# A change to a kernel

A Trainium2 kernel in raw Bass. Each change is traced through the code before it is run; then its result is given, and at the end why.

## The inputs

From the reference program:

~~~python
kernel_name = 'mk_adaln_ffn_d1_seqx_r2_1dd338'
~~~

The reference program's inputs, by name, type and shape:

~~~text
x: float32 [4, 1024, 512]
cond_512: float32 [4, 256]
L0_cond_W: float32 [1536, 512]
L0_cond_b: float32 [512]
L0_ffn_w1: float32 [2048, 512]
L0_ffn_b1: float32 [2048]
L0_ffn_w2: float32 [512, 2048]
L0_ffn_b2: float32 [512]
~~~

## The kernel

This version passes the check below. Parts that the changes do not touch are left out, as marked.

~~~python
from contextlib import ExitStack
import concourse.bass as bass
from concourse import mybir
ALU = mybir.AluOpType
ACT = mybir.ActivationFunctionType
AX = mybir.AxisListType
F32 = mybir.dt.float32
F32R = mybir.dt.float32r
BF16 = mybir.dt.bfloat16
I32 = mybir.dt.int32
I16 = mybir.dt.int16
I8 = mybir.dt.int8
U8 = mybir.dt.uint8
P = 128
TB = 512
EPS = 1e-8
LOWEST = -3.0e38
INT_EDGE = 2.0 ** 31
BANKS = 8
CONDB_AT, B1_AT = 64, 128
def adaln_quantized_ffn(nc, x, cond, cond_w, cond_b, w1, b1, w2, b2, out):
    B, S, D = x.shape
    C = cond.shape[1]
    F = w1.shape[0]
    T = B * S
    NB = T // TB
    KD = D // P
    FT = F // P
    TJ = TB // P
    KC = 2 * KD
    CK = C // P
    Q = P // 4
    SLOTS = NB // 2
    FQ = FT // 4
    WC = 4 * D
# ... lines 36 to 43 stand in the diff
    spill = nc.dram_tensor("hidden_spill", [SLOTS, P, HB], F32, kind="Internal").ap()
    with ExitStack() as ctx:
        def sb(name, shape, dt=F32, stack=ctx):
            return stack.enter_context(nc.sbuf_tensor(name, shape, dt))
        def sem(name):
            return ctx.enter_context(nc.semaphore(name))
        ident = sb("ident", [P, P])
        ident_bf = sb("ident_bf", [P, P], BF16)
        ones_col = sb("ones_col", [P, 1])
        fold = sb("fold", [P, B])
        condb_col = sb("condb_col", [P, KD])
        b1_col = sb("b1_col", [P, FT])
        xsum = sb("xsum", [P, NB * KD])
        raw_max = sb("raw_max", [P, NB * KD])
        bias1 = sb("bias1", [P, KD, B])
        bias1_inv = sb("bias1_inv", [P, KD, B])
        top1 = sb("top1", [P, B, KD])
        col = sb("col", [P, 1])
        s_in = sb("s_in", [P, 1])
        s_in_inv = sb("s_in_inv", [P, 1])
        wmax = sb("wmax", [P, 2, 4])
        winv = sb("winv", [P, 2, 4])
        sw1 = sb("sw1", [P, FT])
        sw2 = sb("sw2", [P, KD])
        s1 = sb("s1", [P, FT])
        s1_inv = sb("s1_inv", [P, FT])
        qb1 = sb("qb1", [P, FT])
        qb1_t = sb("qb1_t", [P, FT])
        qb1_i = sb("qb1_i", [P, FT], I32)
        hmax = sb("hmax", [P, FT])
        htop = sb("htop", [P, FT])
        s_h = sb("s_h", [P, 1])
        s_h_inv = sb("s_h_inv", [P, 1])
        s_quant = sb("s_quant", [P, FT])
        s2_b = sb("s2_b", [P, D])
        b2_b = sb("b2_b", [P, D])
        steps = sb("steps", [P, 2, 4, TB], I16)
        w1_t = sb("w1_t", [P, FT, KD, P], BF16)
        w2_t = sb("w2_t", [P, FT, D], BF16)
# ... lines 83 to 99 stand in the diff
        b1_rows = rows[0:FT, C + P:C + 2 * P]
        bias_in = rows[:, 0:(KD + CK) * Q].rearrange("p (k q) -> p k q", q=Q)
        act_q = pool_r[:, :].bitcast(BF16)
        x_res = pool_r
        w_in = pool_q[:, :].rearrange("p (b c) -> p b c", b=2)
        hid_q = [w1_t[:, :, :, :].rearrange("p f k q -> p f (k q)"),
                 pool_q[:, :].bitcast(BF16).rearrange("p (f t) -> p f t", t=TB)]
        bias_parts = steps[:, 0, 0:2, :].bitcast(F32).rearrange("p a b -> p (a b)")
        diag = steps[:, 1, 3, :].bitcast(F32)[:, 0:P]
        b2_tmp = steps[:, 1, 0:2, :].bitcast(F32).rearrange("p a b -> p (a b)")
# ... lines 110 to 117 stand in the diff
        rows_landed = sem("rows_landed")
        b2_landed = sem("b2_landed")
        w_landed = [sem("w_landed0"), sem("w_landed1")]
        zeroed = sem("zeroed")
        ident_ready = sem("ident_ready")
        dve_step = sem("dve_step")
        cols_turned = sem("cols_turned")
        cw_hi_ready = sem("cw_hi_ready")
        cw_lo_ready = sem("cw_lo_ready")
        x_turned = sem("x_turned")
        hi_ready = sem("hi_ready")
        lo_ready = sem("lo_ready")
        rel_done = sem("rel_done")
        rel_taken = sem("rel_taken")
        winv_ready = sem("winv_ready")
# ... lines 133 to 139 stand in the diff
        parts_ready = sem("parts_ready")
        top_ready = sem("top_ready")
        top_spread = sem("top_spread")
        last_peaked = sem("last_peaked")
        last_taken = sem("last_taken")
        s_in_ready = sem("s_in_ready")
        act_steps_ready = sem("act_steps_ready")
# ... lines 147 to 150 left out
        sw2_copied = sem("sw2_copied")
# ... lines 152 to 155 left out
        xres_landed = [sem("xres_landed0"), sem("xres_landed1")]
# ... lines 157 to 160 left out
        y_done = sem("y_done")
        y_taken = sem("y_taken")
        sums_ready = sem("sums_ready")
        stored = [sem("stored0"), sem("stored1")]
        last_pieces = [(j, bank[TJ + j], slice(0, D)) for j in range(TJ - 1)]
        last_pieces += [(TJ - 1, bank[BANKS - 1], slice(0, D // 2)), (TJ - 1, bank[0], slice(D // 2, D))]
        block = ctx.enter_context(nc.Block())
# ... lines 168 to 176 stand in the diff
                if chunks is w1_chunks:
                    dst = dst.rearrange("p (j d) -> p j d", j=4)
                    src = src.rearrange("a p j d -> (a p) j d")
# ... lines 180 to 228 stand in the diff
                    sp.wait_ge(spilled[par], 16 + 16 * FQ * it)
                    for q in range(FQ):
                        sp.wait_ge(h_taken, BANKS + FT * n + 4 * (q + 1))
                        sp.dma_start(
                            spill[bass.ds(n, 1), :, q * 4 * TB:(q + 1) * 4 * TB].rearrange("a p c -> (a p) c"),
                            hidden[:, bass.ds(n * HB + q * 4 * TB, 4 * TB)]).then_inc(spilled[par], 16)
# ... lines 235 to 241 stand in the diff
                sp.wait_ge(reloaded[par], 16 + 16 * FQ * it)
                for q in range(FQ):
                    sp.wait_ge(hid_ready, 2 + FQ * n + q + 1)
                    sp.dma_start(
                        hidden[:, bass.ds(n * HB + q * 4 * TB, 4 * TB)],
                        spill[bass.ds(n, 1), :, q * 4 * TB:(q + 1) * 4 * TB].rearrange("a p c -> (a p) c")
# ... lines 248 to 255 stand in the diff
                for par in range(2):
                    n = 2 * it + par
# ... lines 258 to 272 stand in the diff
            sp.wait_ge(stored[1], 16 * (SLOTS - 1 + len(last_pieces)))
        @block.gpsimd
        def _(pool):
            pool.memset(ident[:, :], 0.0).then_inc(zeroed, 1)
            pool.memset(ident_bf[:, :], 0.0).then_inc(zeroed, 1)
            pool.wait_ge(zeroed, 2)
# ... lines 279 to 338 stand in the diff
                               start=(k < 4), stop=(k >= KC - 4))
# ... lines 340 to 346 stand in the diff
                mm = pe.matmul(XT[3][:, k * B:(k + 1) * B], bias_parts[:, k * P:(k + 1) * P], fold[:, :],
# ... lines 348 to 366 stand in the diff
            def product1(n, ft):
                pe.wait_ge(h_taken, FT * n + ft + 1)
                for k in range(KD):
                    mm = pe.matmul(bank[ft % BANKS][:, :], w1_t[:, ft, k, :],
                                   act_q[:, bass.ds(n * (KD * TB) + k * TB, TB)],
                                   start=(k == 0), stop=(k == KD - 1))
                mm.then_inc(h_done, 1)
            pe.wait_ge(h_taken, BANKS)
# ... lines 375 to 381 stand in the diff
            for k in range(1, KD):
                pe.wait_ge(first_act_ready, k + 2)
                for ft in range(BANKS):
                    mm = pe.matmul(bank[ft][:, :], w1_t[:, ft, k, :], act_q[:, k * TB:(k + 1) * TB],
                                   start=False, stop=(k == KD - 1))
                    if k == KD - 1:
                        mm.then_inc(h_done, 1)
            for ft in range(BANKS, FT):
                product1(0, ft)
            for blocks in ((1, SLOTS), (SLOTS, NB)):
                with pe.Fori(*blocks) as n:
                    pe.wait_ge(act_q_ready, 1 + n + 1)
# ... lines 394 to 400 stand in the diff
            pe.sem_inc(y_done, 1)
            def product2(n, par, tiles, first=False):
                for ft in range(FT):
                    if first and 0 < ft < 4:
                        pe.wait_ge(first_hid_ready, ft + 2)
                    elif not (first and ft == 0) and ft % 4 == 0:
                        pe.wait_ge(hid_ready, 2 + FQ * n + ft // 4 + 1)
                    for j in tiles:
                        if first and ft == 0 and j % 2 == 0:
                            pe.wait_ge(first_hid_ready, j // 2 + 1)
                        mm = pe.matmul(bank[TJ * par + j][:, :], hid_q[par][:, ft, j * P:(j + 1) * P],
                                       w2_t[:, ft, :], start=(ft == 0), stop=(ft == FT - 1))
                mm.then_inc(y_done, 1)
            for n in range(2):
                pe.wait_ge(y_taken, n + 1)
                product2(n, n, range(TJ), first=(n == 0))
            with pe.Fori(1, NB // 2 - 1) as it:
                for par in range(2):
                    pe.wait_ge(y_taken, 2 * it + par + 1)
                    product2(2 * it + par, par, range(TJ))
            pe.wait_ge(y_taken, NB - 2 + 1)
            product2(NB - 2, 0, range(TJ))
            pe.wait_ge(y_taken, NB - 1 + 1)
            for i, (j, y_bank, cols) in enumerate(last_pieces):
                if i == TJ:
                    pe.wait_ge(y_taken, NB + 1)
                for ft in range(FT):
                    if i == 0 and ft % 4 == 0:
                        pe.wait_ge(hid_ready, 2 + FQ * (NB - 1) + ft // 4 + 1)
                    mm = pe.matmul(y_bank[:, cols], hid_q[1][:, ft, j * P:(j + 1) * P], w2_t[:, ft, cols],
                                   start=(ft == 0), stop=(ft == FT - 1))
# ... lines 432 to 476 stand in the diff
                for k in range(KD):
                    ins = act.activation(act_steps[:, k * TB:(k + 1) * TB],
                                         raw[:, bass.ds((n * KD + k) * TB, TB)], ACT.Identity,
                                         scale=s_in_inv[:, 0:1], bias=bias1_inv[:, k, bass.ds(b, 1)])
                ins.then_inc(act_steps_ready, 1)
                act.wait_ge(act_steps_ready, SLOTS + 1 + n + 1)
                act.activation(act_q[:, bass.ds(n * (KD * TB), KD * TB)], act_steps, ACT.Copy
                               ).then_inc(act_q_ready, 1)
            quantize_act(1, 0)
            with act.Fori(1, B) as b:
                for par in range(2):
                    quantize_act(2 * b + par, b)
            def quantize_hidden(n, slot, q):
                act.wait_ge(hid_ready, FQ * n + q + 1)
                for f in range(4):
                    ft = 4 * q + f
                    ins = act.activation(steps[:, q % 2, f, :], hidden[:, bass.ds(slot * HB + ft * TB, TB)],
                                         ACT.Copy, scale=s_quant[:, ft:ft + 1])
                ins.then_inc(steps_ready, 1)
            act.wait_ge(s_h_ready, 1)
            act.activation(s_quant[:, :], s1[:, :], ACT.Copy, scale=s_h_inv[:, 0:1]).then_inc(s_quant_ready, 1)
            act.wait_ge(s_quant_ready, 1)
            act.sem_inc(steps_ready, 1)
# ... lines 500 to 503 left out
            with act.Fori(2, SLOTS) as slot:
                for q in range(FQ):
                    quantize_hidden(slot, slot, q)
            with act.Fori(0, SLOTS // 2) as it:
                for par in range(2):
                    slot = 2 * it + par
                    act.wait_ge(reloaded[par], 16 + 16 * FQ * (it + 1))
                    for q in range(FQ):
                        quantize_hidden(SLOTS + slot, slot, q)
        @block.vector
        def _(dve):
            done = [0]
            def step(ins):
                done[0] += 1
                ins.then_inc(dve_step, 1)
                dve.wait_ge(dve_step, done[0])
            def mark(ins):
# ... lines 521 to 610 stand in the diff
                                      ).then_inc(mean_ready, 1)
# ... lines 612 to 625 stand in the diff
                all_tops = XT[0][:, 0:P]
                step(dve.tensor_scalar(all_tops, all_tops, 1.0 / 255.0, EPS / 255.0, ALU.mult, ALU.max,
# ... lines 628 to 634 stand in the diff
            for i, (k, cols) in enumerate([(0, slice(0, HALF)), (0, slice(HALF, TB))]
                                          + [(k, slice(0, TB)) for k in range(1, KD)]):
                at = slice(k * TB + cols.start, k * TB + cols.stop)
                step(dve.tensor_scalar(steps[:, 1, k, cols], raw[:, at], bias1[:, k, 0:1],
                                       s_in_inv[:, 0:1], ALU.add, ALU.mult))
                dve.tensor_scalar(act_q[:, at], steps[:, 1, k, cols], 0.0, 255.0,
                                  ALU.max, ALU.min).then_inc(first_act_ready, 1)
                if i == 0:
                    dve.wait_ge(last_taken, 1)
                    dve.sem_inc(h_taken, BANKS)
                if i == 1:
                    dve.tensor_scalar(bias1_inv[:, :, :], bias1[:, :, :], s_in_inv[:, 0:1], None, ALU.mult
                                      ).then_inc(s_in_ready, 1)
            dve.sem_inc(act_steps_ready, 1)
            def rounded(value, as_int, kept):
                step(dve.tensor_copy(as_int, value))
                step(dve.tensor_scalar(kept, value, -INT_EDGE, INT_EDGE, ALU.max, ALU.min))
                step(dve.tensor_tensor(value, value, kept, ALU.subtract))
                step(dve.tensor_tensor(value, value, as_int, ALU.add))
            step(dve.tensor_scalar(s1[:, :], sw1[:, :], s_in[:, 0:1], None, ALU.mult))
# ... lines 655 to 657 left out
            def take_h(n, slot, spill_wait):
                if spill_wait is None:
                    dve.wait_ge(act_steps_ready, 1 + SLOTS * slot)
                else:
                    dve.wait_ge(*spill_wait)
                dve.wait_ge(h_taken, BANKS + FT * n)
                for ft in range(FT):
                    dve.wait_ge(h_done, FT * n + ft + 1)
                    dve.tensor_scalar(hidden[:, bass.ds(slot * HB + ft * TB, TB)], bank[ft % BANKS][:, :],
                                      qb1[:, ft:ft + 1], hmax[:, ft:ft + 1], ALU.add, ALU.max,
                                      accum_out=hmax[:, ft:ft + 1]).then_inc(h_taken, 1)
# ... lines 669 to 671 left out
            dve.wait_ge(sw2_copied, 1)
            step(dve.reciprocal(b2_tmp, s2_b[:, :]))
            step(dve.tensor_tensor(b2_b[:, :], b2_b[:, :], b2_tmp, ALU.mult))
            with dve.Fori(0, SLOTS // 2) as it:
                for par in range(2):
                    slot = 2 * it + par
                    take_h(SLOTS + slot, slot, (spilled[par], 16 + 16 * FQ * (it + 1)))
            dve.wait_ge(h_taken, BANKS + FT * NB)
# ... lines 680 to 682 left out
            dve.sem_inc(s_h_ready, 1)
            dve.sem_inc(hid_ready, 2)
# ... lines 685 to 691 left out
            def finish_last():
                for i, (j, y_bank, cols) in enumerate(last_pieces):
# ... lines 694 to 696 left out
                    dve.tensor_tensor(xs, xs, y, ALU.add).then_inc(y_taken, 1)
            def finish(n, par, slot, landed, casts=()):
                xs = [x_res[:, bass.ds(slot * WC + j * D, D)] for j in range(TJ)]
                ys = [bank[TJ * par + j][:, :] for j in range(TJ)]
                dve.wait_ge(xres_landed[par], landed)
                for j in range(TJ):
                    dve.tensor_tensor(xs[j], xs[j], b2_b[:, :], ALU.add).then_inc(sums_ready, 1)
                dve.wait_ge(y_done, n + 2)
                for j in range(TJ):
                    dve.tensor_tensor(ys[j], ys[j], s2_b[:, :], ALU.mult).then_inc(sums_ready, 1)
                for q in casts:
                    cast_hidden(n + 2, q, par)
                for j in range(TJ):
                    dve.wait_ge(sums_ready, 2 * TJ * n + TJ + j + 1)
                    ins = dve.tensor_tensor(xs[j], xs[j], ys[j], ALU.add)
                ins.then_inc(y_taken, 1)
            dve.sem_inc(y_taken, 1)
# ... lines 714 to 719 left out
            dve.sem_inc(hid_ready, 1)
# ... lines 721 to 725 left out
            dve.sem_inc(y_taken, 1)
# ... lines 727 to 739 left out
            dve.wait_ge(xres_landed[1], 16 * SLOTS)
# ... lines 741 to 743 left out
            dve.wait_ge(dve_step, x_summed)
# ... lines 745 to 766 left out
~~~

## The check

Each version is built for the chip and then run in the instruction-level simulator with its race detector on. The run must end, and the outputs must be finite and agree with the reference within bounds. A version can fail by a data race, a semaphore race, a deadlock, NaN or inf, wrong values, a read of memory that it has not written, or a refusal by the build. The simulator fills memory that was never written with NaN and refuses most reads of bytes that still belong to an earlier tile. The race detector takes semaphore waits and drains, with what follows from them, as order. Queue order serves between TensorE's matmuls and transposes, except in the row-tile case below; on another engine it does not order a compute instruction's write after an earlier compute instruction's read, whatever the distance. It also counts as data races, when nothing orders them, two engines on one PSUM bank and 32-partition quadrant, reads included; two matmuls from different row tiles of one tiling mode into one bank and quadrant; and two Pool instructions in which different Q7 cores both read or both write the same 16 partitions, the cores being counted from each operand's start partition. A wait on an engine's compute instruction covers its earlier compute instructions. Most reads of SBUF or PSUM bytes last written under another tensor's name are refused, padding included.

## Change 1, to the kernel above

~~~diff
--- before.py
+++ after.py
@@ -36,8 +36,14 @@
     HALF = TB // 2
     HB = FT * TB
     assert S == 2 * TB and D == TB and F == WC and NB == 2 * B == 2 * KD and NB % 4 == 0
-    x_blocks = x.rearrange("b s d -> (b s) d").rearrange("(n p j) d -> n p (j d)", p=P, j=TJ)
-    out_blocks = out.rearrange("b s d -> (b s) d").rearrange("(n p j) d -> n p (j d)", p=P, j=TJ)
+    R = 32
+    CG = P // R
+    TQ = TB // R
+    assert CG == KD
+    x_blocks = x.rearrange("b s d -> (b s) d").rearrange("(n j p) d -> n p j d", p=P, j=TJ)
+    x_squares = x.rearrange("b s d -> (b s) d").rearrange("(n q i) (c e) -> n c i q e", q=TQ, i=R, c=CG)
+    out_blocks = out.rearrange("b s d -> (b s) d").rearrange("(n j p) d -> n p j d", p=P, j=TJ)
+    cw_turned = cond_w.rearrange("(g p k) o -> g p k o", p=P, k=KD)
     cw_rows = cond_w.rearrange("(k p) o -> p k o", p=P)
     w1_chunks = w1.rearrange("(c j p) d -> c p j d", p=P, j=4)
     w2_chunks = w2.rearrange("(c p) f -> c p f", p=P)
@@ -83,17 +89,19 @@
         pool_r = sb("pool_r", [P, NB * 1024])
         pool_q = sb("pool_q", [P, 2 * WC])
         with ExitStack() as first:
-            x_in = sb("x_in", [P, 2, TJ, D], F32, first)
+            x_in = sb("x_in", [P, 2, TJ * D], F32, first)
             x_hi = sb("x_hi", [P, 2, KD, TB], F32R, first)
             x_lo = sb("x_lo", [P, 2, KD, TB], F32R, first)
             cw_hi = sb("cw_hi", [P, KD, D], F32R, first)
             cw_lo = sb("cw_lo", [P, KD, D], F32R, first)
         hidden = sb("hidden", [P, SLOTS * HB])
         raw = hidden[:, 2 * HB:4 * HB]
+        x_t = raw[:, (NB - 1) * KD * TB:NB * KD * TB].rearrange("p (k t) -> p k t", k=KD)
         cw_in = pool_r[:, 0:KD * D].rearrange("p (k o) -> p k o", k=KD)
         cw_rest = pool_r[:, KD * D:3 * KD * D].rearrange("p (k o) -> p k o", k=KC)
         w_steps = pool_r[:, 3 * KD * D:3 * KD * D + WC // 4].bitcast(I8)
-        w_bf = pool_r[:, 3 * KD * D + WC // 4:3 * KD * D + WC // 4 + WC // 2].bitcast(BF16)
+        w_bf = [pool_r[:, 3 * KD * D + WC // 4:3 * KD * D + WC // 4 + WC // 2].bitcast(BF16),
+                pool_r[:, WC // 2:WC].bitcast(BF16)]
         rows = pool_r[:, 15 * WC // 4:4 * WC]
         cond_rows = rows[0:B, 0:C].rearrange("b (k p) -> b k p", k=CK)
         condb_rows = rows[0:KD, C:C + P]
@@ -110,8 +118,8 @@
         steps_u8 = steps[:, :, :, :].bitcast(U8).rearrange("p a b t -> p (a b t)")
         bank = [ctx.enter_context(nc.psum_tensor(f"bank{i}", [P, 512], F32)) for i in range(BANKS)]
         XT = bank[0:4]
-        REL = bank[4:6]
-        x0_landed = sem("x0_landed")
+        REL = bank[4:8]
+        x0_landed = [sem(f"x0_landed{j}") for j in range(TJ)]
         x_landed = [sem("x_landed0"), sem("x_landed1")]
         cw_landed = [sem(f"cw_landed{k}") for k in range(KD)]
         rest_landed = sem("rest_landed")
@@ -133,7 +141,7 @@
         sw_ready = sem("sw_ready")
         w_steps_ready = sem("w_steps_ready")
         w_bf_ready = sem("w_bf_ready")
-        w_turned = sem("w_turned")
+        w_turned = [sem("w_turned0"), sem("w_turned1")]
         cols_taken = sem("cols_taken")
         mean_ready = sem("mean_ready")
         bias_done = sem("bias_done")
@@ -168,9 +176,9 @@
         @block.sync
         def _(sp):
             def load_x(n, par):
-                sp.dma_start(x_in[:, par, :, :].rearrange("p j d -> p (j d)"),
-                             x_blocks[bass.ds(n, 1), :, :].rearrange("a p c -> (a p) c")
-                             ).then_inc(x_landed[par], 16)
+                for c in range(CG):
+                    sp.dma_start(x_in[c * R:(c + 1) * R, par, :].rearrange("i (q e) -> i q e", q=TQ),
+                                 x_squares[n, c, :, :, :]).then_inc(x_landed[par], 16)
             def load_w(chunks, n, par):
                 dst = w_in[:, par, :]
                 src = chunks[bass.ds(n, 1)]
@@ -180,49 +188,40 @@
                 else:
                     src = src.rearrange("a p f -> (a p) f")
                 sp.dma_start(dst, src).then_inc(w_landed[par], 16)
-            def load_half(h, landed):
-                half = slice(h * TJ // 2, (h + 1) * TJ // 2)
-                sp.dma_start(x_in[:, 0, half, :].rearrange("p j d -> p (j d)"),
-                             x_blocks[0, :, half.start * D:half.stop * D]).then_inc(landed, 16)
-            def load_cw(chunks):
-                for k in chunks:
-                    sp.dma_start(cw_in[:, k, :], cw_rows[:, k, :]).then_inc(cw_landed[k], 16)
-            load_half(0, x0_landed)
-            load_cw(range(KD // 2))
-            load_half(1, x_landed[0])
-            sp.dma_start(cond_rows, cond.rearrange("b (k p) -> b k p", p=P)).then_inc(rows_landed, 16)
-            sp.dma_start(condb_rows, cond_b.rearrange("(k p) -> k p", p=P)).then_inc(rows_landed, 16)
-            sp.dma_start(b1_rows, b1.rearrange("(k p) -> k p", p=P)).then_inc(rows_landed, 16)
-            load_cw(range(KD // 2, KD))
-            load_x(1, 1)
+            for j in range(TJ):
+                sp.dma_start(x_in[:, 0, j * D:(j + 1) * D], x_blocks[0, :, j, :]).then_inc(x0_landed[j], 16)
+            sp.dma_start(x_in[:, 1, :].rearrange("p (j d) -> p j d", d=D), x_blocks[1]).then_inc(x_landed[1], 16)
             load_w(w1_chunks, 0, 0)
-            load_w(w1_chunks, 1, 1)
             for par in range(2):
                 sp.sem_inc(spilled[par], 16)
                 sp.sem_inc(reloaded[par], 16)
             def turn_w(n):
-                sp.wait_ge(w_bf_ready, 1 + n + 1)
+                sp.wait_ge(w_bf_ready, n + 1)
                 if n < KD:
                     dst = w1_t[:, 4 * n:4 * n + 4, :, :].rearrange("p f k q -> p (f k) q")
                 else:
                     dst = w2_t[:, :, (n - KD) * P:(n - KD + 1) * P]
-                sp.dma_start_transpose(dst, w_bf).then_inc(w_turned, 16)
-            for n in range(2):
-                sp.wait_ge(x_turned, KD * (n + 1))
-                load_x(n + 2, n)
-                sp.wait_ge(w_steps_ready, 4 * (n + 1))
-                load_w(w1_chunks, n + 2, n)
-                if n == 1:
-                    sp.dma_start(cw_rest, cw_rows[:, KD:3 * KD, :]).then_inc(rest_landed, 16)
+                sp.dma_start_transpose(dst, w_bf[n % 2]).then_inc(w_turned[n % 2], 16)
+            sp.wait_ge(x_turned, KD)
+            load_x(2, 0)
+            load_w(w1_chunks, 1, 1)
+            for n in range(NB):
+                if n + 3 < NB:
+                    sp.wait_ge(x_turned, KD * (n + 2))
+                    load_x(n + 3, (n + 1) % 2)
+                if n + 2 < NB:
+                    sp.wait_ge(w_steps_ready, 4 * (n + 1))
+                    if n + 2 < KD:
+                        load_w(w1_chunks, n + 2, n % 2)
+                    else:
+                        load_w(w2_chunks, n + 2 - KD, n % 2)
+                turn_w(n)
+                if n == 2:
+                    sp.dma_start(cw_rest[:, 0:KD, :], cw_turned[1]).then_inc(rest_landed, 16)
+                if n == 3:
+                    sp.dma_start(cw_rest[:, KD:KC, :], cw_rows[:, 2 * KD:3 * KD, :]).then_inc(rest_landed, 16)
+                if n == 5:
                     sp.dma_start(b2_b[:, :], b2.partition_broadcast(P)).then_inc(b2_landed, 16)
-                turn_w(n)
-            for n in range(2, NB):
-                if n + 2 < NB:
-                    sp.wait_ge(x_turned, KD * (n + 1))
-                    load_x(n + 2, n % 2)
-                    sp.wait_ge(w_steps_ready, 4 * (n + 1))
-                    load_w(w2_chunks, n - 2, n % 2)
-                turn_w(n)
             with sp.Fori(0, SLOTS // 2) as it:
                 for par in range(2):
                     n = 2 * it + par
@@ -235,7 +234,8 @@
             for i in range(SLOTS):
                 sp.wait_ge(h_done, FT * (2 * i + 2))
                 sp.wait_ge(xres_landed[i % 2], 16 * (i // 2))
-                sp.dma_start(x_res[:, i * WC:(i + 1) * WC], x_blocks[i + SLOTS]).then_inc(xres_landed[i % 2], 16)
+                sp.dma_start(x_res[:, i * WC:(i + 1) * WC].rearrange("p (j d) -> p j d", d=D), x_blocks[i + SLOTS]
+                             ).then_inc(xres_landed[i % 2], 16)
             for par in range(2):
                 sp.wait_ge(spilled[par], 16 + 16 * FQ * SLOTS // 2)
             def reload(n, it, par):
@@ -248,8 +248,9 @@
                     ).then_inc(reloaded[par], 16)
             def store(n, slot, blk, par):
                 sp.wait_ge(y_taken, 2 + n + 1)
-                sp.dma_start(out_blocks[bass.ds(blk, 1), :, :].rearrange("a p c -> (a p) c"),
-                             x_res[:, bass.ds(slot * WC, WC)]).then_inc(stored[par], 16)
+                sp.dma_start(out_blocks[bass.ds(blk, 1), :, :, :].rearrange("a p j d -> (a p) j d"),
+                             x_res[:, bass.ds(slot * WC, WC)].rearrange("p (j d) -> p j d", d=D)
+                             ).then_inc(stored[par], 16)
             with sp.Fori(0, SLOTS // 2) as it:
                 for par in range(2):
                     reload(2 * it + par, it, par)
@@ -258,15 +259,15 @@
                     store(n, n, n + SLOTS, par)
                     sp.wait_ge(stored[par], 16 * (it + 1))
                     sp.wait_ge(xres_landed[par], 16 * (SLOTS // 2 + it))
-                    sp.dma_start(x_res[:, bass.ds(n * WC, WC)],
-                                 x_blocks[bass.ds(n, 1), :, :].rearrange("a p c -> (a p) c")
+                    sp.dma_start(x_res[:, bass.ds(n * WC, WC)].rearrange("p (j d) -> p j d", d=D),
+                                 x_blocks[bass.ds(n, 1), :, :, :].rearrange("a p j d -> (a p) j d")
                                  ).then_inc(xres_landed[par], 16)
             for n in range(SLOTS - 1):
                 store(n + SLOTS, n, n, n % 2)
             n = SLOTS - 1
             for i, (j, _, cols) in enumerate(last_pieces):
                 sp.wait_ge(y_taken, 2 + NB - 1 + i + 1)
-                sp.dma_start(out_blocks[n, :, j * D + cols.start:j * D + cols.stop],
+                sp.dma_start(out_blocks[n, :, j, cols],
                              x_res[:, n * WC + j * D + cols.start:n * WC + j * D + cols.stop]
                              ).then_inc(stored[1], 16)
             sp.wait_ge(stored[0], 16 * SLOTS)
@@ -279,60 +280,81 @@
             for m in (ident, ident_bf):
                 pool.affine_select(out=m[:, :], in_=m[:, :], compare_op=ALU.not_equal, fill=1.0, base=0,
                                    pattern=[[-1, P]], channel_multiplier=1).then_inc(ident_ready, 1)
+            for n in range(2, NB):
+                for k in range(KD):
+                    pool.wait_ge(hi_ready, KD * n + k + 1)
+                    pool.tensor_tensor(x_lo[:, n % 2, k, :], x_t[:, k, :], x_hi[:, n % 2, k, :].bitcast(F32),
+                                       ALU.subtract).then_inc(lo_ready, 1)
         @block.tensor
         def _(pe):
             pe.wait_ge(ident_ready, 2)
             def keep_warm(products, moving, free_bank):
                 for _ in range(products):
                     pe.matmul(free_bank[:, 0:moving.shape[-1]], ident_bf[:, :], moving, start=True, stop=True)
-            def turn_x(n, it, par):
-                pe.wait_ge(x_landed[par], 16 * (it + 1))
-                for k in range(KD):
-                    pe.wait_ge(lo_ready, KD * (n - 1) + k + 1)
-                    for j in range(TJ):
-                        mm = pe.transpose(XT[k][:, j * P:(j + 1) * P], x_in[:, par, j, k * P:(k + 1) * P],
-                                          ident[:, :])
-                    mm.then_inc(x_turned, 1)
-            def relation(n, par, ot):
-                pe.wait_ge(rel_taken, KD * n + ot + 1)
+            def turned_by_pe(n, j, k):
+                return pe.transpose(XT[k][:, j * P:(j + 1) * P],
+                                    x_in[:, n, j * D:(j + 1) * D].rearrange("p (r k) -> p k r", k=KD)[:, k, :],
+                                    ident[:, :])
+            def product(n, k, ot, w, v):
+                return pe.matmul(REL[ot][:, :], w[:, k, ot * P:(ot + 1) * P], v[:, n % 2, k, :],
+                                 start=(k == 0 and w is cw_hi and v is x_hi),
+                                 stop=(k == KD - 1 and w is cw_lo))
+            def relation(n, ot):
+                pe.wait_ge(rel_taken, KD * (n - 1) + ot + 1)
                 for k in range(KD):
                     if ot == 0:
                         pe.wait_ge(lo_ready, KD * n + k + 1)
-                        pe.wait_ge(cw_lo_ready, k + 1)
-                    for m, (w, v) in enumerate(((cw_hi, x_hi), (cw_hi, x_lo), (cw_lo, x_hi))):
-                        mm = pe.matmul(REL[ot % 2][:, :], w[:, k, ot * P:(ot + 1) * P], v[:, par, k, :],
-                                       start=(k == 0 and m == 0), stop=(k == KD - 1 and m == 2))
+                    for w, v in ((cw_hi, x_hi), (cw_hi, x_lo), (cw_lo, x_hi)):
+                        mm = product(n, k, ot, w, v)
                 mm.then_inc(rel_done, 1)
-            for h, landed in enumerate((x0_landed, x_landed[0])):
-                keep_warm((20, 9)[h], ident_bf[:, :], REL[0])
-                pe.wait_ge(landed, 16)
+            keep_warm(26, ident_bf[:, :], REL[0])
+            for j in range(TJ):
+                pe.wait_ge(x0_landed[j], 16)
                 for k in range(KD):
-                    for j in range(h * TJ // 2, (h + 1) * TJ // 2):
-                        mm = pe.transpose(XT[k][:, j * P:(j + 1) * P], x_in[:, 0, j, k * P:(k + 1) * P],
-                                          ident[:, :])
-                    if h == 1:
+                    mm = turned_by_pe(0, j, k)
+                    if j == TJ - 1:
                         mm.then_inc(x_turned, 1)
+                keep_warm(3, ident_bf[:, :], REL[1])
+            for k in range(KD - 1):
+                pe.wait_ge(cw_hi_ready, k + 1)
+                pe.wait_ge(hi_ready, k + 1)
+                for ot in range(KD):
+                    product(0, k, ot, cw_hi, x_hi)
+                pe.wait_ge(cw_lo_ready, k + 1)
+                for ot in range(KD):
+                    product(0, k, ot, cw_lo, x_hi)
+                pe.wait_ge(lo_ready, k + 1)
+                for ot in range(KD):
+                    product(0, k, ot, cw_hi, x_lo)
             pe.wait_ge(rows_landed, 48)
-            turned = bank[7]
+            turned = bank[0]
             for k in range(CK):
                 pe.transpose(turned[:, k * B:(k + 1) * B], cond_rows[:, k, :], ident[0:B, 0:B])
             pe.transpose(turned[:, CONDB_AT:CONDB_AT + KD], condb_rows, ident[0:KD, 0:KD])
             pe.transpose(turned[:, B1_AT:B1_AT + FT], b1_rows, ident[0:FT, 0:FT]).then_inc(cols_turned, 1)
-            with pe.Fori(0, NB // 2 - 1) as it:
-                for par in range(2):
-                    n = 2 * it + par
-                    relation(n, par, 0)
-                    turn_x(n + 1, it + par, 1 - par)
-                    for ot in range(1, KD):
-                        relation(n, par, ot)
-            n = NB - 2
-            relation(n, 0, 0)
-            turn_x(n + 1, NB // 2 - 1, 1)
-            for ot in range(1, KD):
-                relation(n, 0, ot)
+            k = KD - 1
+            pe.wait_ge(cw_hi_ready, KD)
+            pe.wait_ge(hi_ready, KD)
+            for ot in range(KD):
+                product(0, k, ot, cw_hi, x_hi)
+            pe.wait_ge(lo_ready, KD)
+            pe.wait_ge(cw_lo_ready, KD)
+            for ot in range(KD):
+                product(0, k, ot, cw_hi, x_lo)
+                product(0, k, ot, cw_lo, x_hi).then_inc(rel_done, 1)
+                if ot == 0:
+                    pe.wait_ge(x_landed[1], 16)
+                    pe.wait_ge(cols_taken, 1)
+                    for kk in range(KD):
+                        for j in range(TJ):
+                            mm = turned_by_pe(1, j, kk)
+                        mm.then_inc(x_turned, 1)
+            for n in range(1, NB - 1):
+                for ot in range(KD):
+                    relation(n, ot)
             pe.wait_ge(mean_ready, 2)
             pe.wait_ge(lo_ready, KD * (NB - 1) + 1)
-            pe.wait_ge(rest_landed, 16)
+            pe.wait_ge(rest_landed, 32)
             for k in range(KC):
                 v = bias_in[:, k if k < KD else KD + (k - KD) % CK, :]
                 mm = pe.matmul(XT[0][(k % 4) * Q:(k % 4 + 1) * Q, :], v, cw_rest[:, k, :],
@@ -340,7 +362,7 @@
             mm.then_inc(bias_done, 1)
             n = NB - 1
             for ot in range(2):
-                relation(n, 1, ot)
+                relation(n, ot)
             pe.wait_ge(lo_ready, KD * NB)
             pe.wait_ge(parts_ready, 1)
             for k in range(KD):
@@ -348,19 +370,20 @@
                                start=True, stop=True)
             mm.then_inc(bias_done, 1)
             for ot in range(2, KD):
-                relation(n, 1, ot)
+                relation(n, ot)
             def spread_top(count):
                 pe.wait_ge(top_ready, count)
                 pe.matmul(XT[0][:, 0:P], ones_col[:, 0:1].to_broadcast([P, P]), diag, start=True, stop=True
                           ).then_inc(top_spread, 1)
             warm_w1 = w1_t[:, 0, :, :].rearrange("p k q -> p (k q)")
-            pe.wait_ge(cols_taken, 1)
-            pe.wait_ge(w_turned, 16 * KD)
+            pe.wait_ge(rel_taken, NB * KD - 1)
+            for par in range(2):
+                pe.wait_ge(w_turned[par], 16 * KD // 2)
             keep_warm(4, warm_w1, bank[6])
             spread_top(1)
             pe.wait_ge(sw_ready, NB)
             for k in range(KD):
-                mm = pe.matmul(bank[BANKS - 1][:, k * P:(k + 1) * P], sw2[:, k:k + 1].to_broadcast([P, P]),
+                mm = pe.matmul(bank[3][:, k * P:(k + 1) * P], sw2[:, k:k + 1].to_broadcast([P, P]),
                                ident[:, :], start=True, stop=True)
             mm.then_inc(sw2_spread, 1)
             keep_warm(1, warm_w1, bank[6])
@@ -375,7 +398,7 @@
             for h in range(2):
                 pe.wait_ge(first_act_ready, h + 1)
                 for ft in range(BANKS):
-                    if h == 0 and ft == BANKS - 1:
+                    if h == 0 and ft == 3:
                         pe.wait_ge(sw2_copied, 1)
                     pe.matmul(bank[ft][:, h * HALF:(h + 1) * HALF], w1_t[:, ft, 0, :],
                               act_q[:, h * HALF:(h + 1) * HALF], start=(h == 0), stop=False)
@@ -394,7 +417,8 @@
                     for ft in range(FT):
                         product1(n, ft)
             pe.wait_ge(h_taken, FT * (NB - 1) + BANKS + 11)
-            pe.wait_ge(w_turned, 16 * NB)
+            for par in range(2):
+                pe.wait_ge(w_turned[par], 16 * NB // 2)
             keep_warm(6, w2_t[:, 0, :], bank[2])
             spread_top(2)
             keep_warm(5, w2_t[:, 0, :], bank[2])
@@ -432,45 +456,47 @@
                 mm.then_inc(y_done, 1)
         @block.scalar
         def _(act):
-            def take_hi(n, par, chunks=range(KD)):
-                for k in chunks:
-                    act.wait_ge(x_turned, KD * n + k + 1)
-                    act.activation(x_hi[:, par, k, :], XT[k][:, :], ACT.Copy,
-                                   accum_out=xsum[:, bass.ds(n * KD + k, 1)]).then_inc(hi_ready, 1)
-            def quantize_w(n, par, w2_rows):
+            def take_hi(n, k):
+                act.wait_ge(x_turned, KD * n + k + 1)
+                act.activation(x_hi[:, n % 2, k, :], XT[k][:, :] if n < 2 else x_t[:, k, :],
+                               ACT.Copy, accum_out=xsum[:, n * KD + k:n * KD + k + 1]).then_inc(hi_ready, 1)
+            def quantize_w(n, w2_rows):
                 act.wait_ge(winv_ready, n + 1)
-                act.wait_ge(w_bf_ready, 1 + n)
+                act.wait_ge(w_bf_ready, n)
                 for j in range(4):
-                    s = 0 if w2_rows else j
-                    act.activation(w_steps[:, j * D:(j + 1) * D], w_in[:, par, j * D:(j + 1) * D], ACT.Copy,
-                                   scale=winv[:, par, s:s + 1]).then_inc(w_steps_ready, 1)
+                    t = 0 if w2_rows else j
+                    act.activation(w_steps[:, j * D:(j + 1) * D], w_in[:, n % 2, j * D:(j + 1) * D], ACT.Copy,
+                                   scale=winv[:, n % 2, t:t + 1]).then_inc(w_steps_ready, 1)
+                act.wait_ge(w_steps_ready, 4 * (n + 1))
+                if n >= 2:
+                    act.wait_ge(w_turned[n % 2], 16 * (n // 2))
+                if n == 1:
+                    act.wait_ge(cw_lo_ready, KD)
+                act.activation(w_bf[n % 2], w_steps, ACT.Copy).then_inc(w_bf_ready, 1)
             act.sem_inc(act_q_ready, 2)
             act.sem_inc(act_steps_ready, SLOTS + 1)
-            def take_cw(k):
+            for k in range(KD):
+                act.dma_start(cw_in[:, k, :], cw_turned[0, :, k, :]).then_inc(cw_landed[k], 16)
+            act.dma_start(cond_rows, cond.rearrange("b (k p) -> b k p", p=P)).then_inc(rows_landed, 16)
+            act.dma_start(condb_rows, cond_b.rearrange("(k p) -> k p", p=P)).then_inc(rows_landed, 16)
+            act.dma_start(b1_rows, b1.rearrange("(k p) -> k p", p=P)).then_inc(rows_landed, 16)
+            for k in range(KD):
                 act.wait_ge(cw_landed[k], 16)
                 act.activation(cw_hi[:, k, :], cw_in[:, k, :], ACT.Copy).then_inc(cw_hi_ready, 1)
-            for k in range(KD // 2):
-                take_cw(k)
-            take_hi(0, 0, range(KD // 2))
-            for k in range(KD // 2, KD):
-                take_cw(k)
-                take_hi(0, 0, [k])
-            with act.Fori(0, KD // 2) as it:
-                for par in range(2):
-                    n = 2 * it + par
-                    take_hi(n + 1, 1 - par)
-                    quantize_w(n, par, False)
-            for n in range(KD, NB):
+                take_hi(0, k)
+            for n in range(NB):
                 if n + 1 < NB:
-                    take_hi(n + 1, (n + 1) % 2)
-                quantize_w(n, n % 2, True)
+                    for k in range(KD):
+                        take_hi(n + 1, k)
+                quantize_w(n, n >= KD)
             act.wait_ge(last_peaked, 1)
-            act.activation(raw[:, (NB * KD - 1) * TB:NB * KD * TB], REL[1][:, :], ACT.Copy).then_inc(last_taken, 1)
+            act.activation(raw[:, (NB * KD - 1) * TB:NB * KD * TB], REL[KD - 1][:, :], ACT.Copy).then_inc(last_taken, 1)
             act.wait_ge(sw2_spread, 1)
-            act.activation(s2_b[:, :], bank[BANKS - 1][:, :], ACT.Copy).then_inc(sw2_copied, 1)
+            act.activation(s2_b[:, :], bank[3][:, :], ACT.Copy).then_inc(sw2_copied, 1)
             act.wait_ge(last_taken, 1)
             act.wait_ge(s_in_ready, 1)
-            act.wait_ge(w_turned, 16 * NB)
+            for par in range(2):
+                act.wait_ge(w_turned[par], 16 * NB // 2)
             act_steps = steps_u8[:, 0:KD * TB]
             def quantize_act(n, b):
                 act.wait_ge(act_q_ready, 1 + n)
@@ -521,90 +547,64 @@
                 done[0] += 1
                 ins.then_inc(dve_step, 1)
                 return done[0]
-            def take_lo(n, par, chunks=range(KD)):
-                for k in chunks:
-                    dve.wait_ge(hi_ready, KD * n + k + 1)
-                    dve.tensor_tensor(x_lo[:, par, k, :], XT[k][:, :], x_hi[:, par, k, :].bitcast(F32),
-                                      ALU.subtract).then_inc(lo_ready, 1)
+            def take_lo(n, k):
+                dve.wait_ge(hi_ready, KD * n + k + 1)
+                dve.tensor_tensor(x_lo[:, n, k, :], XT[k][:, :], x_hi[:, n, k, :].bitcast(F32),
+                                  ALU.subtract).then_inc(lo_ready, 1)
+            def turn_x(n):
+                dve.wait_ge(x_landed[n % 2], 16 * (CG * (n // 2) + n % 2))
+                dve.wait_ge(rel_done, KD * (n - 1))
+                squares = x_in[:, n % 2, :].rearrange("p (q r k) -> p k q r", q=TQ, k=KD)
+                for k in range(KD):
+                    if n > 2:
+                        dve.wait_ge(lo_ready, KD * (n - 1) + k + 1)
+                    dve.transpose(x_t[:, k, :].rearrange("p (q i) -> p q i", i=R),
+                                  squares[:, k, :, :]).then_inc(x_turned, 1)
             def take_relation(n, ot):
                 dve.wait_ge(rel_done, KD * n + ot + 1)
-                dve.tensor_scalar(raw[:, bass.ds((n * KD + ot) * TB, TB)], REL[ot % 2][:, :], 1.0, None,
-                                  ALU.mult, ALU.max, accum_out=raw_max[:, bass.ds(n * KD + ot, 1)]
+                dve.tensor_scalar(raw[:, (n * KD + ot) * TB:(n * KD + ot + 1) * TB], REL[ot][:, :], 1.0, None,
+                                  ALU.mult, ALU.max, accum_out=raw_max[:, n * KD + ot:n * KD + ot + 1]
                                   ).then_inc(rel_taken, 1)
-            def scale_w(n, it, par, w2_rows):
-                base = done[0] + 2 * n
+            def scale_w(n, w2_rows):
                 cols = 1 if w2_rows else 4
-                dve.wait_ge(w_landed[par], 16 * (it + 1))
-                dve.tensor_reduce(wmax[:, par, 0:cols], w_in[:, par, :].rearrange("p (j d) -> p j d", j=cols),
-                                  AX.X, ALU.max, apply_absolute_value=True).then_inc(dve_step, 1)
-                dve.wait_ge(dve_step, base + 1)
-                dve.tensor_scalar(wmax[:, par, 0:cols], wmax[:, par, 0:cols], EPS, 1.0 / 127.0, ALU.max, ALU.mult
-                                  ).then_inc(dve_step, 1)
-                dve.wait_ge(dve_step, base + 2)
-                dve.tensor_copy(sw2[:, bass.ds(n - KD, 1)] if w2_rows else sw1[:, bass.ds(4 * n, 4)],
+                par = n % 2
+                dve.wait_ge(w_landed[par], 16 * (n // 2 + 1))
+                step(dve.tensor_reduce(wmax[:, par, 0:cols], w_in[:, par, :].rearrange("p (j d) -> p j d", j=cols),
+                                       AX.X, ALU.max, apply_absolute_value=True))
+                step(dve.tensor_scalar(wmax[:, par, 0:cols], wmax[:, par, 0:cols], EPS, 1.0 / 127.0,
+                                       ALU.max, ALU.mult))
+                dve.tensor_copy(sw2[:, n - KD:n - KD + 1] if w2_rows else sw1[:, 4 * n:4 * n + 4],
                                 wmax[:, par, 0:cols]).then_inc(sw_ready, 1)
                 dve.reciprocal(winv[:, par, 0:cols], wmax[:, par, 0:cols]).then_inc(winv_ready, 1)
-            def cast_w(n):
-                dve.wait_ge(w_steps_ready, 4 * (n + 1))
-                dve.wait_ge(w_turned, 16 * n)
-                dve.tensor_copy(w_bf, w_steps).then_inc(w_bf_ready, 1)
             step(dve.memset(ones_col[:, :], 1.0))
             step(dve.memset(hmax[:, :], LOWEST))
             step(dve.memset(raw_max[:, :], LOWEST))
-            dve.sem_inc(rel_taken, 2)
-            dve.sem_inc(w_bf_ready, 1)
-            def take_cw_lo(k):
+            for k in range(KD):
                 dve.wait_ge(cw_landed[k], 16)
                 dve.wait_ge(cw_hi_ready, k + 1)
                 dve.tensor_tensor(cw_lo[:, k, :], cw_in[:, k, :], cw_hi[:, k, :].bitcast(F32), ALU.subtract
                                   ).then_inc(cw_lo_ready, 1)
-            for k in range(KD // 2):
-                take_cw_lo(k)
-            take_lo(0, 0, range(KD // 2))
-            for k in range(KD // 2, KD):
-                take_cw_lo(k)
-                take_lo(0, 0, [k])
+                take_lo(0, k)
             dve.wait_ge(ident_ready, 1)
             step(dve.tensor_reduce(fold[:, :], ident[:, :].rearrange("p (g q) -> p q g", q=Q)[:, 0:B, :],
                                    AX.X, ALU.add))
             dve.wait_ge(cols_turned, 1)
             step(dve.memset(rows[:, 0:(KD + CK) * Q], 0.0))
             step(dve.tensor_copy(bias_in[:, KD:KD + CK, 0:B],
-                                 bank[7][:, 0:CK * B].rearrange("p (k b) -> p k b", k=CK)))
-            step(dve.tensor_copy(condb_col[:, :], bank[7][:, CONDB_AT:CONDB_AT + KD]))
-            dve.tensor_copy(b1_col[:, :], bank[7][:, B1_AT:B1_AT + FT]).then_inc(cols_taken, 1)
-            def phase1_block(n, it, par, w2_rows, last, means=False):
-                if last:
-                    scale_w(n, it, par, w2_rows)
-                    dve.wait_ge(bias_done, 1)
-                    dve.tensor_copy(bias_parts, XT[0][:, :]).then_inc(parts_ready, 1)
-                    take_relation(n, 0)
-                else:
-                    take_relation(n, 0)
-                    scale_w(n, it, par, w2_rows)
-                    take_lo(n + 1, 1 - par, range(KD - 1))
-                take_relation(n, 1)
-                if not last:
-                    take_lo(n + 1, 1 - par, [KD - 1])
-                if last:
-                    cast_w(n)
-                    done[0] += 2 * NB
-                    dve.wait_ge(bias_done, 2)
-                    for k in range(KD):
-                        ins = dve.tensor_scalar(bias1[:, k, :], XT[3][:, k * B:(k + 1) * B],
-                                                condb_col[:, k:k + 1], None, ALU.add)
-                    step(ins)
-                take_relation(n, 2)
-                if not last:
-                    cast_w(n)
-                if last:
-                    dve.wait_ge(rel_taken, 2 + NB * KD - 1)
-                    step(dve.tensor_tensor(top1[:, :, :], by_batch[:, 0], by_batch[:, 1], ALU.max))
-                    step(dve.tensor_tensor(top1[:, :, :], top1[:, :, :],
-                                           bias1[:, :, :].rearrange("p k b -> p b k"), ALU.add))
-                    step(dve.tensor_reduce(col[:, :], top1[:, :, :], AX.XY, ALU.max))
-                    return
-                elif means:
+                                 bank[0][:, 0:CK * B].rearrange("p (k b) -> p k b", k=CK)))
+            step(dve.tensor_copy(condb_col[:, :], bank[0][:, CONDB_AT:CONDB_AT + KD]))
+            dve.tensor_copy(b1_col[:, :], bank[0][:, B1_AT:B1_AT + FT]).then_inc(cols_taken, 1)
+            for ot in range(KD):
+                take_relation(0, ot)
+                take_lo(1, ot)
+            for n in range(1, NB - 1):
+                turn_x(n + 1)
+                if n == 1:
+                    scale_w(0, False)
+                for ot in range(KD - 1):
+                    take_relation(n, ot)
+                scale_w(n, n >= KD)
+                if n == NB - 2:
                     halves = xsum[:, :].rearrange("p (b h k) -> p h k b", h=2, k=KD)
                     dve.wait_ge(hi_ready, NB * KD)
                     dve.tensor_tensor(bias_in[:, 0:KD, 0:B], halves[:, 0], halves[:, 1], ALU.add
@@ -612,14 +612,25 @@
                     dve.wait_ge(mean_ready, 1)
                     dve.tensor_scalar(bias_in[:, 0:KD, 0:B], bias_in[:, 0:KD, 0:B], 1.0 / S, None, ALU.mult
                                       ).then_inc(mean_ready, 1)
-                take_relation(n, 3)
+                take_relation(n, KD - 1)
             by_batch = raw_max[:, :].rearrange("p (b h k) -> p h b k", h=2, k=KD)
-            with dve.Fori(0, KD // 2) as it:
-                for par in range(2):
-                    phase1_block(2 * it + par, it, par, False, False)
-            for n in range(KD, NB - 1):
-                phase1_block(n, n // 2, n % 2, True, False, means=(n == NB - 2))
-            phase1_block(NB - 1, NB // 2 - 1, 1, True, True)
+            n = NB - 1
+            scale_w(n, True)
+            dve.wait_ge(bias_done, 1)
+            dve.tensor_copy(bias_parts, XT[0][:, :]).then_inc(parts_ready, 1)
+            take_relation(n, 0)
+            take_relation(n, 1)
+            dve.wait_ge(bias_done, 2)
+            for k in range(KD):
+                ins = dve.tensor_scalar(bias1[:, k, :], XT[3][:, k * B:(k + 1) * B],
+                                        condb_col[:, k:k + 1], None, ALU.add)
+            step(ins)
+            take_relation(n, 2)
+            dve.wait_ge(rel_taken, NB * KD - 1)
+            step(dve.tensor_tensor(top1[:, :, :], by_batch[:, 0], by_batch[:, 1], ALU.max))
+            step(dve.tensor_tensor(top1[:, :, :], top1[:, :, :],
+                                   bias1[:, :, :].rearrange("p k b -> p b k"), ALU.add))
+            step(dve.tensor_reduce(col[:, :], top1[:, :, :], AX.XY, ALU.max))
             def scale_of(count, scale, inverse):
                 dve.tensor_scalar(diag, ident[:, :], col[:, 0:1], None, ALU.mult).then_inc(top_ready, 1)
                 dve.wait_ge(top_spread, count)
@@ -628,7 +639,7 @@
                                        accum_out=scale[:, :]))
                 step(dve.reciprocal(inverse[:, :], scale[:, :]))
             dve.wait_ge(rel_done, NB * KD)
-            dve.tensor_scalar(bias_parts, REL[1][:, :], bias1[:, KD - 1, B - 1:B], col[:, 0:1],
+            dve.tensor_scalar(bias_parts, REL[KD - 1][:, :], bias1[:, KD - 1, B - 1:B], col[:, 0:1],
                               ALU.add, ALU.max, accum_out=col[:, :]).then_inc(last_peaked, 1)
             dve.wait_ge(last_peaked, 1)
             scale_of(1, s_in, s_in_inv)
~~~

### Trace

1. Hunks in diff order.
 - Setup: R=32, CG=4, TQ=16; new token order "(n j p)" in `x_blocks`/`out_blocks`; `x_squares`, `cw_turned`.
 - Buffers: `x_in` flattened; `x_t` is the last 2048 columns of `raw`; `w_bf` becomes two buffers.
 - PSUM and semaphores: REL becomes banks 4-7; `x0_landed` and `w_turned` become lists.
 - sync: four square DMAs per block, new order, `cw_rest` in two DMAs, 3-D reload/store forms.
 - gpsimd: `x_lo` for blocks 2..7.
 - tensor: PE turns blocks 0 and 1 only; columns turned in bank 0; `sw2` spread in bank 3.
 - scalar: weight DMAs, `take_hi`, cast to `w_bf`.
 - vector: `turn_x` by DVE transposes, steps counted in Python, prologue and tail unrolled.

2. Sizes. The assert and D=TB=512 give KD=4, NB=8, B=4, FT=16, WC=2048, HB=8192, SLOTS=4. `x_in`, `x_hi`, `x_lo` are 16 KiB each and `cw_hi`, `cw_lo` 8 KiB each: 64 KiB, exactly `2*HB` fp32. `raw` starts after them, so `x_t` (raw columns 14336..16383) touches none of them. No new SBUF tensor is allocated, and PSUM still holds eight banks.

3. Do the two ways of turning x agree? PE: column slice d=4r+k of token j*128+p goes to partition r, column j*128+p. DVE: `x_in[32c+i, 128q+e]` holds x[32q+i, 128c+e]; `squares[:, k]` takes e=4r+k, and a 32x32 block transpose puts it at partition 32c+r, column 32q+i. That is d=4(32c+r)+k at its natural token. Both match `cw_turned[0]`, row 4p+k. The column sums use that same order and meet `cw_turned[1]`; the cond part keeps `(k p)` and meets `cw_rows[:, 8:12]`. The output's token j*128+p matches the `hid_q` slice j*P and residual column j*D. Values agree.

4. Landing counts. `x_landed[1]` gets 16 for block 1, then 64 per odd block: block 3 waits 16*(4+1)=80, block 7 waits 208. `x_landed[0]`: block 2 waits 64, block 6 waits 192. Each next load follows `x_turned` of the previous user of that half: `load_x(3)` waits 8, `load_x(4)` waits 12, `load_x(7)` waits 24. No later DMA can fill an earlier count.

5. Can `x_t` be overwritten early? `turn_x(3)` at k waits `lo_ready` 8+k+1, raised by Pool after it waited `hi_ready` for ACT's read, so both readers are finished. `turn_x(2)` writes it first. For block 7, `take_relation(7, 0)` writes over k=0 after `rel_done` 29, and `relation(7, 0)` waited for `lo_ready` 29..32. All readers are done there too.

6. Double buffers `x_hi`/`x_lo`: `turn_x(n)` waits `rel_done` 4(n-1), so products of n-2 have ended before `x_turned` lets ACT and then Pool write. For n=2 that is 4, the last block 0 product. `lo_ready` changes producer from DVE to Pool; Pool's first increment descends from `turn_x(2)`, after `take_lo(1, 3)`. `x_turned` passes from PE to DVE after `rel_done` 4, which follows all block 1 transposes.

7. PSUM. Block 0 products use banks 4-7, with `start` at k=0 hi-hi only. Relation 1 at `ot` waits `rel_taken` ot+1; relation 7 waits 25+ot. Bank 0 takes `turned` after `lo_ready` 3, thus after both readers of XT[0]. DVE reads it and raises `cols_taken`, awaited before block 1 is turned; `lo_ready` 4 was awaited before that for XT[3]. The bias product into bank 0 follows `lo_ready` 29, past block 1's readers.

8. Bank 3 and bank 7 at the tail. PE waits `rel_taken` 31 = 28+3; `take_relation(7, 2)` comes after the bias1 read of XT[3], so bank 3 is free, and bank 6 is free for `keep_warm`. Bank 7 is read by DVE, then by ACT after `last_peaked`; `h_taken` rises by 8 only after `last_taken`. Bank 3 is rewritten only at `ft == 3` after `sw2_copied`.

9. Weight path. `w_bf[0]` is pool_r 6656..7679, just below rows at 7680. `w_bf[1]` is 1024..2047, the `cw_in` columns of k=2,3; at n=1 ACT waits `cw_lo_ready` 4, and each of those followed `cw_hi_ready`. At n=2 it waits `w_turned[0]` 16, at n=7 `w_turned[1]` 48. Block 4's transpose is issued after count 32 on `w_turned[0]` and block 5's after count 32 on `w_turned[1]`, so PE's wait for 32 on each parity cannot be filled early. Later `act_q` block 1 overwrites `w_bf[1]` after both reach 64. Transposes stay on the SP stream, so no two transposing streams are in flight together, as the Trainium skill's DMA page demands; ACT's DMAs are plain.

10. `w_steps` reuse waits `w_bf_ready` n, the cast of n-1. `wmax` is rewritten two blocks later, and the `step` waits of the block between cover its readers. `winv` is rewritten after `w_landed`, whose load followed `w_steps_ready` of the last user.

11. Is there a cycle? SP n=0 needs x_turned 8, w_steps 4, w_bf 1. ACT gets winv 1 from `scale_w(0)`, after `turn_x(2)`, which needs only `load_x(2)` and `rel_done` 4. Middle n=4: `turn_x(5)` needs `load_x(5)` at SP n=2, behind `w_bf_ready` 2, from winv 2 in DVE n=1. End: DVE n=6 waits `hi_ready` 32; ACT needs `turn_x(7)`, already issued, and `quantize_w(5)`, whose winv came at n=5. `scale_w(7)` needs SP n=5 and w_steps 24, satisfied. PE's `cols_taken` wait precedes nothing that DVE needs for it, since `cols_turned` was raised earlier.

12. Legality. Pool's `tensor_tensor` reads `x_t` and `x_hi`, both SBUF, from partition 0. The DVE transpose works in 32x32 blocks SBUF to SBUF, with equal [128,16,32] shapes. The Trainium skill's Vector page gives that block size but not fp32 strided 3-D operands, so builder acceptance is the open point. DMA shapes [32,16,128] agree on both sides. The three ACT row DMAs total 48.

13. Weighing: no count, layout or ordering fault appeared. The riskiest new access is `x_t` shared by DVE, ACT and Pool inside `raw`; `dve.wait_ge(lo_ready, KD * (n - 1) + k + 1)` closes it, together with PE's `lo_ready` wait for the last block. Left over is the transpose's operand form. The forecast is a pass.

Verdict before the run: it passes the check (chance of passing: 82 in 100).

### Result

The version passed the check. It also gave the right result on a Trainium2 chip.

## Why change 1 passed

A near version failed with a semaphore race:

~~~text
SemaphoreRace: Activation (I-2047) waits for semaphore $130 w_turned >= 16, which can be met by SP (I-76) (incremented it to 16) and also by SP (I-85) (incremented it to 32): on hardware the wait may pass after either.
~~~

From that version to this one:

~~~diff
--- before.py
+++ after.py
@@ -102,5 +102,5 @@
         w_steps = pool_r[:, 3 * KD * D:3 * KD * D + WC // 4].bitcast(I8)
         w_bf = [pool_r[:, 3 * KD * D + WC // 4:3 * KD * D + WC // 4 + WC // 2].bitcast(BF16),
-                pool_r[:, 0:WC // 2].bitcast(BF16)]
+                pool_r[:, WC // 2:WC].bitcast(BF16)]
         rows = pool_r[:, 15 * WC // 4:4 * WC]
         cond_rows = rows[0:B, 0:C].rearrange("b (k p) -> b k p", k=CK)
@@ -142,5 +142,5 @@
         w_steps_ready = sem("w_steps_ready")
         w_bf_ready = sem("w_bf_ready")
-        w_turned = sem("w_turned")
+        w_turned = [sem("w_turned0"), sem("w_turned1")]
         cols_taken = sem("cols_taken")
         mean_ready = sem("mean_ready")
@@ -202,5 +202,5 @@
                 else:
                     dst = w2_t[:, :, (n - KD) * P:(n - KD + 1) * P]
-                sp.dma_start_transpose(dst, w_bf[n % 2]).then_inc(w_turned, 16)
+                sp.dma_start_transpose(dst, w_bf[n % 2]).then_inc(w_turned[n % 2], 16)
             sp.wait_ge(x_turned, KD)
             load_x(2, 0)
@@ -378,5 +378,6 @@
             warm_w1 = w1_t[:, 0, :, :].rearrange("p k q -> p (k q)")
             pe.wait_ge(rel_taken, NB * KD - 1)
-            pe.wait_ge(w_turned, 16 * KD)
+            for par in range(2):
+                pe.wait_ge(w_turned[par], 16 * KD // 2)
             keep_warm(4, warm_w1, bank[6])
             spread_top(1)
@@ -417,5 +418,6 @@
                         product1(n, ft)
             pe.wait_ge(h_taken, FT * (NB - 1) + BANKS + 11)
-            pe.wait_ge(w_turned, 16 * NB)
+            for par in range(2):
+                pe.wait_ge(w_turned[par], 16 * NB // 2)
             keep_warm(6, w2_t[:, 0, :], bank[2])
             spread_top(2)
@@ -468,5 +470,5 @@
                 act.wait_ge(w_steps_ready, 4 * (n + 1))
                 if n >= 2:
-                    act.wait_ge(w_turned, 16 * (n - 1))
+                    act.wait_ge(w_turned[n % 2], 16 * (n // 2))
                 if n == 1:
                     act.wait_ge(cw_lo_ready, KD)
@@ -494,5 +496,6 @@
             act.wait_ge(last_taken, 1)
             act.wait_ge(s_in_ready, 1)
-            act.wait_ge(w_turned, 16 * NB)
+            for par in range(2):
+                act.wait_ge(w_turned[par], 16 * NB // 2)
             act_steps = steps_u8[:, 0:KD * TB]
             def quantize_act(n, b):
~~~

The easiest place to break is the reuse of the two `w_bf` buffers. Before cast 2, ACT must know that transpose 0 has finished reading `w_bf[0]`. It waits `act.wait_ge(w_turned[n % 2], 16 * (n // 2))`, that is `w_turned[0]` at 16. Only transposes 0, 2, 4 and 6 raise that semaphore. SP issues transpose 2 after `sp.wait_ge(w_bf_ready, n + 1)` reaches 3, which cast 2 raises after ACT's wait. So only transpose 0 can meet it. The odd side works alike: cast 3 waits `w_turned[1]` at 16, and transpose 3 needs that cast.

The near version used one `w_turned` and waited `16 * (n - 1)`, also 16 at n=2. Casts 0 and 1 had no such wait, so transposes 0 and 1 could be in flight together, both on that semaphore. The message names Activation waiting for 16, met by SP (I-76) or SP (I-85), likely transposes 0 and 1.

The rule is in the message. The DMA skill page gives the reason: a DMA raises its semaphore in parts as engines finish, so two DMAs in flight can fill a count before the first has landed, and it asks for one semaphore per in-flight slot. Cast 2 could then overwrite `w_bf[0]` under transpose 0; that damage was not run.

The trace in hindsight. The forecast was right. Step 9 decided it: at n=2 `w_turned[0]` at 16, at n=7 `w_turned[1]` at 48, and block 4's transpose issued only after count 32, all recount. It gives the gating explicitly for PE's wait; for ACT's own waits it lists the values but does not say that transpose n follows cast n. Steps 4 to 8 and 11 also recount: 80, 208, 64 and 192 for `x_landed`, 31 for `rel_taken`, 24 for `w_steps_ready`. Step 12 left the fp32 strided operands of `dve.transpose` open; the build, the simulator and the chip run settle that they are accepted and give right values here.

To carry over. When a single buffer fed to DMAs becomes two, check for every wait on their completion semaphore whether a further DMA on that semaphore can already be in flight before those it counts have landed. With one semaphore per buffer, confirm that the next DMA on it is issued only after the wait has passed, or after the DMAs that the wait counts have landed.
